# A change to a kernel

A Trainium2 kernel in raw Bass. Each change is traced through the code before it is run; then its result is given, and at the end why.

## The inputs

From the reference program:

~~~python
kernel_name = 'mk_adj_preln_d2_adj_512_1dd73d'
~~~

The reference program's inputs, by name, type and shape:

~~~text
x: float32 [128, 128, 512]
adj: float32 [128, 128, 128]
L0_gnn_W: float32 [8, 512, 64]
L0_gnn_b: float32 [8, 64]
L0_gnn_a_self: float32 [8, 64]
L0_gnn_a_neigh: float32 [8, 64]
L1_gnn_W1: float32 [1024, 512]
L1_gnn_b1: float32 [1024]
L1_gnn_gamma: float32 [1024]
L1_gnn_beta: float32 [1024]
L1_gnn_W2: float32 [512, 1024]
L1_gnn_b2: float32 [512]
~~~

## The kernel

This version passes the check below. Parts that the changes do not touch are left out, as marked.

~~~python
import concourse.bass as bass
from concourse import mybir
from contextlib import ExitStack
F32 = mybir.dt.float32
F32R = mybir.dt.float32r
ALU = mybir.AluOpType
ACT = mybir.ActivationFunctionType
X = mybir.AxisListType.X
P = 128
AHEAD = 4
UNROLL = 4
EPS = 1e-5
SLOPE = 0.2
ABSENT = -float(2 ** 36)
TINY = 1e-30
class Graph:
    def __init__(self, base, loop=None):
        self.base, self.loop = base, loop
    def plus(self, n):
        return Graph(self.base + n, self.loop)
    def within(self, total):
        return self.loop is not None or 0 <= self.base < total
    def slot(self, ring):
        return self.base % ring
    def has(self, back):
        return self.loop is not None or self.base >= back
    def count(self, back=0, per=1):
        n = (self.base + 1 - back) * per
        return n if self.loop is None else self.loop * (UNROLL * per) + n
    def uses(self, ring, per):
        n = (self.base // ring + 1) * per
        return n if self.loop is None else self.loop * (UNROLL // ring * per) + n
def turns(eng, turn, total, before={}):
    loops = (total - AHEAD - 2) // UNROLL
    for t in range(-AHEAD, 1):
        if t in before:
            before[t]()
        turn(Graph(t))
    with eng.Fori(0, loops) as k:
        for u in range(1, UNROLL + 1):
            turn(Graph(u, k))
    for t in range(1 + loops * UNROLL, total + 1):
        turn(Graph(t))
def gnn_two_layers(nc, x, adj2, W0T, b0, a_self, a_neigh, W1T, b1, gammaT, betaT, W2T, b2, out):
    NG, N, D = x.shape
    HEADS = a_self.shape[0]
    UN = D // HEADS
    DH = W1T.shape[1]
    DC, HC = D // P, DH // P
    HALF = 512
    HH = HEADS // 2
    CB = HC // 2
    UE = UN + 1
    D2 = D // 2
    EW = 2 * HEADS
    ctx = ExitStack()
    with ctx:
        def sb(name, shape, dt=F32):
            return ctx.enter_context(nc.sbuf_tensor(name, shape, dt))
        def sem(name):
            return ctx.enter_context(nc.semaphore(name))
        W0_hi, W0_lo = (sb(n, [P, DC, 2, D2 + EW], F32R) for n in ("W0_hi", "W0_lo"))
        W1_hi, W1_lo = (sb(n, [P, DC, DH], F32R) for n in ("W1_hi", "W1_lo"))
        W2_hi, W2_lo = (sb(n, [P, HC, D], F32R) for n in ("W2_hi", "W2_lo"))
        raw = sb("raw", [P, 4, 4 * HALF])
        ident = sb("ident", [P, P])
        ones = sb("ones", [P, P])
        halfpow = sb("halfpow", [P, 1])
        eps = sb("eps", [P, 1])
        neg_one = sb("neg_one", [P, 1])
        absent = sb("absent", [P, 1])
        b0_bc = sb("b0_bc", [P, D])
# ... lines 73 to 76 left out
        x_in = sb("x_in", [P, 4, D])
# ... lines 78 to 84 left out
        G = sb("G", [P, 4, N + 2])
# ... lines 86 to 89 left out
        mv0 = sb("mv0", [P, 2])
        mv1 = sb("mv1", [P, 2])
        mv2 = sb("mv2", [P, 2])
        ve0, ve1, ve2 = sb("ve0", [P, 1]), sb("ve1", [P, 1]), sb("ve2", [P, 1])
        rs0, rs1, rs2 = sb("rs0", [P, 1]), sb("rs1", [P, 1]), sb("rs2", [P, 1])
        nm0, nm1 = sb("nm0", [P, 1]), sb("nm1", [P, 1])
        nb0, nb1 = sb("nb0", [P, 1]), sb("nb1", [P, 1])
        xn = sb("xn", [P, D])
        h0 = sb("h0", [P, DC, 2, N], F32R)
        feats = sb("feats", [P, 2, HEADS, UE])
        e_blk = sb("e_blk", [P, 32])
        eT = sb("eT", [P, 32])
# ... lines 102 to 109 left out
        rden = sb("rden", [P, HEADS])
        x1 = sb("x1", [P, 2, D])
        h = sb("h", [P, 2, D])
        rest = sb("rest", [P, 2, D])
        hg_hi, hg_lo = sb("hg_hi", [P, D], F32R), sb("hg_lo", [P, D], F32R)
        r = sb("r", [P, DH])
        rT_hi, rT_lo = sb("rT_hi", [P, DH], F32R), sb("rT_lo", [P, DH], F32R)
        z = sb("z", [P, D])
        z_hi, z_lo = sb("z_hi", [P, D], F32R), sb("z_lo", [P, D], F32R)
        y = raw[:, 1, 0:2 * D].rearrange("p (s n) -> p s n", s=2)
        o_sc = raw[:, 1, 2 * D:3 * D]
        def bank(name, n=1):
            return ctx.enter_context(nc.psum_tensor(name, [P, n * HALF], F32))
# ... lines 123 to 125 left out
        p_ta = bank("p_ta")
        p_tb = bank("p_tb")
        p_fa = bank("p_fa")
        p_fb = bank("p_fb")
        p_G = p_tb[:, 0:N + 1]
        p_o = p_att[:, :].rearrange("p (b c) -> p b c", b=2)[:, :, 0:HH * UE].rearrange("p b (h u) -> p b h u", u=UE)
        s_in = [sem(f"s_in{i}") for i in range(4)]
        s_out = [sem(f"s_out{i}") for i in range(2)]
        s_vectors, s_small = sem("s_vectors"), sem("s_small")
        s_raw = [sem(f"s_raw{i}") for i in range(5)]
        k_ones, k_ident = sem("k_ones"), sem("k_ident")
        k_prod_self, k_prod_neigh, k_pulled, k_wa_hi, k_wa_lo, k_e_pad = (sem("k_" + n) for n in ("prod_self", "prod_neigh", "pulled", "wa_hi", "wa_lo", "e_pad"))
        k_hi, k_lo0, k_lo1, k_lo2 = sem("k_hi"), sem("k_lo0"), sem("k_lo1"), sem("k_lo2")
        k_sums, k_sums_sb, k_mean, k_mean_sb, k_cent = sem("k_sums"), sem("k_sums_sb"), sem("k_mean"), sem("k_mean_sb"), sem("k_cent")
        s_stats0, s_mv0, s_ve0, s_rs0, s_nm0, s_nb0, s_xn, s_xnT = (sem("s_" + n) for n in ("stats0", "mv0", "ve0", "rs0", "nm0", "nb0", "xn", "xnT"))
        s_h0_hi, s_h0_lo, s_feats, s_feats_sb = (sem("s_" + n) for n in ("h0_hi", "h0_lo", "feats", "feats_sb"))
        s_e_blk, s_es_low, s_eT, s_en_out, s_en_bc, s_u = (sem("s_" + n) for n in ("e_blk", "es_low", "eT", "en_out", "en_bc", "u"))
        s_absent, s_mask, s_max, s_neg_s, s_neg_m, s_shifts, s_att = (sem("s_" + n) for n in ("absent", "mask", "max", "neg_s", "neg_m", "shifts", "att"))
        s_exp, s_attT, s_attT_sb, s_o, s_rden, s_osc, s_x1 = (sem("s_" + n) for n in ("exp", "attT", "attT_sb", "o", "rden", "osc", "x1"))
        s_inc, s_sizes, s_row, s_cnt1, s_inv0, s_inv, s_beT, s_G, s_G_sb = (sem("s_" + n) for n in ("inc", "sizes", "row", "cnt1", "inv0", "inv", "beT", "G", "G_sb"))
        s_stats1, s_mv1, s_ve1, s_rs1, s_nm1, s_nb1, s_h, s_xh, s_rest = (sem("s_" + n) for n in ("stats1", "mv1", "ve1", "rs1", "nm1", "nb1", "h", "xh", "rest"))
        s_hg, s_hg_hi, s_hg_lo, s_w1, s_pre, s_r = (sem("s_" + n) for n in ("hg", "hg_hi", "hg_lo", "w1", "pre", "r"))
        s_stats2, s_mv2, s_ve2, s_rs2, s_rT, s_rT_hi, s_rT_lo = (sem("s_" + n) for n in ("stats2", "mv2", "ve2", "rs2", "rT", "rT_hi", "rT_lo"))
        s_w2, s_z, s_z_hi, s_z_lo, s_y, s_y_sb = (sem("s_" + n) for n in ("w2", "z", "z_hi", "z_lo", "y", "y_sb"))
        s_G_hi, s_G_lo = sem("s_G_hi"), sem("s_G_lo")
        en_rows = nc.dram_tensor("en_rows", [HEADS, N], F32, kind="Internal").ap()
        block = ctx.enter_context(nc.Block())
        W0v, W1v, W2v = (w.rearrange("(c p) n -> p c n", p=P) for w in (W0T, W1T, W2T))
        PIECES = [
# ... lines 155 to 160 left out
        def piece(n):
            return raw[:, n % 4, :].rearrange("p (c n) -> p c n", c=4)
        def as_laid(n):
            return piece(n) if n else raw[:, 0, :].rearrange("p (c b n) -> p c b n", c=4, b=2)
        SMALL = 5
        a_bc = h
        wa_raw = r[:, 0:2 * DC * HEADS].rearrange("p (a c n) -> p a c n", a=2, c=DC)
        prod_self = att[:, :, :].rearrange("p h n -> p (h n)")
        prod_neigh = [attT[:, :, :].rearrange("p h n -> p (h n)")[:, 0:D], attT[:, :, :].rearrange("p h n -> p (h n)")[:, D:2 * D],
                      rest[:, 0, :], rest[:, 1, :]]
        sums_sb, mean_sb = z, raw[:, 2, 0:D]
        @block.sync
        def _(sp):
            def load(g):
                if g.has(4):
                    sp.wait_ge(s_x1, g.count(4))
                    sp.wait_ge(s_inc, g.count(4))
                    sp.wait_ge(s_mask, g.count(4))
                    sp.wait_ge(s_row, g.count(4))
                s = g.slot(4)
                n = g.base if g.loop is None else g.loop * UNROLL + g.base
                sp.dma_start(x_in[:, s, :], x[bass.ds(n, 1), :, :].rearrange("a p d -> p (a d)")).then_inc(s_in[s], 16)
                sp.dma_start(adj_in[:, s, :, :], adj2[bass.ds(n, 1), :, :, :].rearrange("a p t n -> p (a t) n")).then_inc(s_in[s], 16)
            def load_piece(n):
                if n == 4:
                    sp.wait_ge(k_prod_self, DC)
                    sp.wait_ge(k_prod_neigh, DC)
                    sp.wait_ge(k_lo0, 1)
                sp.dma_start(piece(n), PIECES[n][0]).then_inc(s_raw[n], 16)
            def bc(v, n):
                return v.rearrange("(a n) -> a n", a=1).broadcast_to([P, n])
            load(Graph(0))
            load_piece(0)
            sp.dma_start(a_bc[:, 0, :], bc(a_self.rearrange("h u -> (h u)"), D)).then_inc(s_vectors, 16)
            sp.dma_start(a_bc[:, 1, :], bc(a_neigh.rearrange("h u -> (h u)"), D)).then_inc(s_vectors, 16)
            load_piece(1)
            load(Graph(1))
            sp.dma_start(gamma_beta[:, 0, :], gammaT).then_inc(s_small, 16)
            sp.dma_start(gamma_beta[:, 1, :], betaT).then_inc(s_small, 16)
            sp.dma_start(b0_bc[:, :], bc(b0.rearrange("h u -> (h u)"), D)).then_inc(s_small, 16)
            sp.dma_start(b1_bc[:, :], bc(b1, DH)).then_inc(s_small, 16)
            sp.dma_start(b2_bc[:, :], bc(b2, D)).then_inc(s_small, 16)
            load_piece(2)
            load_piece(3)
            load(Graph(2))
            load_piece(4)
            load(Graph(3))
            def turn(t):
                g = t.plus(4)
                if g.within(NG) and (g.loop is not None or g.base >= 4):
                    load(g)
                g = t.plus(2)
                if g.within(NG):
                    sp.wait_ge(s_eT, g.count())
                    for q in range(4):
                        sp.dma_start(en_rows[:, 32 * q:32 * (q + 1)], eT[32 * q:32 * q + HEADS, :]).then_inc(s_en_out, 16)
                    sp.wait_ge(s_en_out, g.count(per=64))
                    sp.dma_start(u[:, g.slot(2), :, :].rearrange("p h n -> p (h n)"),
                                 en_rows.rearrange("(a h) n -> a (h n)", a=1).broadcast_to([P, HEADS * N])).then_inc(s_en_bc, 16)
                g = t.plus(-1)
                if g.within(NG):
                    sp.wait_ge(s_y_sb, g.count())
                    n = g.base if g.loop is None else g.loop * UNROLL + g.base
                    sp.dma_start(out[bass.ds(n, 1), :, :].rearrange("a p d -> p (a d)"), y[:, g.slot(2), :]).then_inc(s_out[g.slot(2)], 16)
            turns(sp, turn, NG)
            for i in range(2):
                sp.wait_ge(s_out[i], 16 * (NG // 2))
        @block.gpsimd
        def _(pool):
            nc.gpsimd.memset(ident[:, :], 0.0).then_inc(k_ones, 1)
            nc.gpsimd.memset(ones[:, :], 1.0).then_inc(k_ones, 1)
            nc.gpsimd.memset(halfpow[:, :], -0.5).then_inc(k_ones, 1)
            nc.gpsimd.memset(eps[:, :], EPS).then_inc(k_ones, 1)
            nc.gpsimd.memset(neg_one[:, :], -1.0).then_inc(k_ones, 1)
# ... lines 235 to 240 left out
            def split_rest(n, his, lo):
                pool.wait_ge(k_hi, his)
                nc.gpsimd.tensor_tensor(PIECES[n][2], as_laid(n), PIECES[n][1], ALU.subtract).then_inc(lo, 1)
            def setup_w0():
                pool.wait_ge(s_raw[0], 16)
                pool.wait_ge(s_vectors, 32)
                for c in range(DC):
                    nc.gpsimd.tensor_tensor(prod_neigh[c], piece(0)[:, c, :], a_bc[:, 1, :], ALU.mult).then_inc(k_prod_neigh, 1)
                split_rest(0, 1, k_lo0)
            def setup_w2():
                for n in (3, 4):
                    split_rest(n, n + 1, k_lo2)
            def rstd(g, mv, ve, rs, s_mv, s_ve, s_rs, s_free, nm=None, s_nm=None):
                pool.wait_ge(s_mv, g.count())
                nc.gpsimd.tensor_tensor(ve[:, :], mv[:, 1:2], eps[:, :], ALU.add).then_inc(s_ve, 1)
                if g.has(1):
                    pool.wait_ge(s_free, g.count(1))
                if nm is not None:
                    nc.gpsimd.tensor_tensor(nm[:, :], mv[:, 0:1], neg_one[:, :], ALU.mult).then_inc(s_nm, 1)
                pool.wait_ge(s_ve, g.count())
                nc.gpsimd.tensor_tensor(rs[:, :], ve[:, :], halfpow[:, :], ALU.pow).then_inc(s_rs, 1)
            def shift(g, nm, rs, nb, s_nm, s_rs, s_nb):
                pool.wait_ge(s_nm, g.count())
                pool.wait_ge(s_rs, g.count())
                nc.gpsimd.tensor_tensor(nb[:, :], nm[:, :], rs[:, :], ALU.mult).then_inc(s_nb, 1)
            def turn(t):
                g = t.plus(4)
                if g.within(NG):
                    rstd(g, mv0, ve0, rs0, s_mv0, s_ve0, s_rs0, s_xn, nm0, s_nm0)
                    shift(g, nm0, rs0, nb0, s_nm0, s_rs0, s_nb0)
                g = t.plus(2)
                if g.within(NG):
                    pool.wait_ge(s_in[g.slot(4)], g.uses(4, 32))
                    if g.has(1):
                        pool.wait_ge(s_u, g.count(1))
                    nc.gpsimd.tensor_tensor(mask[:, :], ones[:, :], adj_in[:, g.slot(4), 0, :], ALU.subtract).then_inc(s_absent, 1)
                    pool.wait_ge(s_absent, g.count())
                    nc.gpsimd.tensor_tensor(mask[:, :], mask[:, :], absent[:, :].broadcast_to([P, N]), ALU.mult).then_inc(s_mask, 1)
                    pool.wait_ge(s_mask, g.count())
                    pool.wait_ge(s_en_bc, g.count(per=16))
                    nc.gpsimd.tensor_tensor(u[:, g.slot(2), :, :], u[:, g.slot(2), :, :],
                                            mask[:, :].unsqueeze(1).broadcast_to([P, HEADS, N]), ALU.add).then_inc(s_u, 1)
                g = t
                if g.within(NG):
                    rstd(g, mv2, ve2, rs2, s_mv2, s_ve2, s_rs2, s_z)
                g = t.plus(1)
                if g.within(NG):
                    if g.has(1):
                        pool.wait_ge(s_h, g.count(1))
                    pool.wait_ge(s_ve1, g.count())
                    nc.gpsimd.tensor_tensor(rs1[:, :], ve1[:, :], halfpow[:, :], ALU.pow).then_inc(s_rs1, 1)
                    shift(g, nm1, rs1, nb1, s_nm1, s_rs1, s_nb1)
                g = t.plus(2)
                if g.within(NG):
                    pool.wait_ge(s_inv, g.count())
                    if g.has(1):
                        pool.wait_ge(s_G, g.count(1))
                    nc.gpsimd.tensor_tensor(beT[:, 0:N], inc[:, g.slot(2), 1, :],
                                            inv[:, g.plus(-1).slot(4), 1:2].broadcast_to([P, N]), ALU.mult).then_inc(s_beT, 1)
                    nc.gpsimd.tensor_copy(beT[:, N:N + 1], adj_in[:, g.slot(4), 1, 0:1]).then_inc(s_row, 1)
                g = t.plus(1)
                if g.within(NG):
                    s = g.slot(2)
                    if g.has(2):
                        pool.wait_ge(s_y_sb, g.count(2))
                    pool.wait_ge(s_h, g.count())
                    pool.wait_ge(s_x1, g.count())
                    nc.gpsimd.tensor_tensor(rest[:, s, :], x1[:, s, :], h[:, s, :], ALU.add).then_inc(s_xh, 1)
                    if g.base == 0:
                        pool.wait_ge(s_small, SMALL * 16)
                    pool.wait_ge(s_xh, g.count())
                    nc.gpsimd.tensor_tensor(rest[:, s, :], rest[:, s, :], b2_bc[:, :], ALU.add).then_inc(s_rest, 1)
                g = t
                if g.within(NG):
                    pool.wait_ge(s_G_hi, g.count())
                    if g.has(1):
                        pool.wait_ge(s_y, g.count(1))
                    nc.gpsimd.tensor_tensor(G_lo[:, :], G[:, g.slot(4), 0:N], G_hi[:, :],
                                            ALU.subtract).then_inc(s_G_lo, 1)
                    pool.wait_ge(s_z_hi, g.count())
                    nc.gpsimd.tensor_tensor(z_lo[:, :], z[:, :], z_hi[:, :], ALU.subtract).then_inc(s_z_lo, 1)
            turns(pool, turn, NG, {-3: setup_w0, 0: setup_w2})
        @block.scalar
        def _(act):
            def rounded(n):
                act.wait_ge(s_raw[n], 16)
                if n >= 3:
                    act.wait_ge(k_cent, n - 2)
                nc.scalar.activation(PIECES[n][1], as_laid(n), ACT.Copy).then_inc(k_hi, 1)
            def copy_sums():
                act.wait_ge(k_sums, 1)
                nc.scalar.activation(sums_sb[0:2, :], p_w1a[0:2, :], ACT.Copy).then_inc(k_sums_sb, 1)
            def copy_means():
                act.wait_ge(k_mean, 2)
                act.wait_ge(k_lo1, 2)
                nc.scalar.activation(mean_sb, p_w1a[:, :], ACT.Copy, scale=1.0 / DH).then_inc(k_mean_sb, 1)
                nc.scalar.activation(t_bc[:, :], p_tb[:, :], ACT.Copy).then_inc(k_mean_sb, 1)
            rounded(0)
            def exps(g, half):
                act.wait_ge(s_shifts, g.count())
                if g.has(1):
                    act.wait_ge(s_attT, g.count(1))
                    act.wait_ge(s_att, g.count(1, per=2))
                for i in range(half * HH, (half + 1) * HH):
                    nc.scalar.activation(att[:, i, :], u[:, g.slot(2), i, :], ACT.Exp, bias=shifts[:, 0, i:i + 1])
                    last = nc.scalar.activation(att_low[:, i, :], u[:, g.slot(2), i, :], ACT.Exp, bias=shifts[:, 1, i:i + 1],
                                                scale=SLOPE)
                last.then_inc(s_exp, 1)
            def turn(t):
                g = t.plus(3)
                if g.within(NG):
                    act.wait_ge(s_xnT, g.count())
                    if g.has(1):
                        act.wait_ge(s_feats, g.count(1))
                    nc.scalar.activation(h0[:, :, 0, :], p_ta[:, :].rearrange("p (c n) -> p c n", n=N), ACT.Relu).then_inc(s_h0_hi, 1)
                if t.plus(1).within(NG):
                    exps(t.plus(1), 1)
                g = t
                if g.within(NG):
                    act.wait_ge(s_pre, g.count(per=2) - 1)
                    nc.scalar.activation(r[:, 0:HALF], r[:, 0:HALF], ACT.Relu).then_inc(s_r, 1)
                g = t.plus(4)
                if g.within(NG):
                    act.wait_ge(s_nb0, g.count())
                    if g.has(1):
                        act.wait_ge(s_xnT, g.count(1))
                    nc.scalar.activation(xn[:, :], x_in[:, g.slot(4), :], ACT.Identity, bias=nb0[:, :],
                                         scale=rs0[:, :]).then_inc(s_xn, 1)
                g = t
                if g.within(NG):
                    act.wait_ge(s_rT, g.count(per=2) - 1)
                    if g.has(1):
                        act.wait_ge(s_w2, g.count(1))
                    nc.scalar.activation(rT_hi[:, 0:HALF], p_ta[:, :], ACT.Copy).then_inc(s_rT_hi, 1)
                    act.wait_ge(s_pre, g.count(per=2))
                    nc.scalar.activation(r[:, HALF:DH], r[:, HALF:DH], ACT.Relu).then_inc(s_r, 1)
# ... lines 377 to 380 left out
                        act.wait_ge(s_o, g.count(1))
                    nc.scalar.activation(attT[:, :, :].rearrange("p h n -> p (h n)"), p_att[:, :],
                                         ACT.Copy).then_inc(s_attT_sb, 1)
                if t.base == -1:
                    copy_sums()
                if t.base == -1:
                    copy_means()
# ... lines 388 to 424 left out
            def setup_w1a():
                rounded(1)
            def setup_w1b():
                rounded(2)
            def setup_w2b():
                rounded(4)
            turns(act, turn, NG, {-2: setup_w1a, -1: setup_w1b, 0: setup_w2b})
        @block.vector
        def _(dve):
# ... lines 434 to 459 left out
            def rest_of(n):
                dve.wait_ge(k_hi, n + 1)
                nc.vector.tensor_tensor(PIECES[n][2], piece(n), PIECES[n][1], ALU.subtract).then_inc(k_lo1, 1)
            def centre(m):
                for c in range(CB):
                    last = nc.vector.scalar_tensor_tensor(
                        piece(3 + m)[:, c, :], piece(3 + m)[:, c, :], gamma_beta[:, 0, m * CB + c:m * CB + c + 1],
                        mean_sb, ALU.mult, ALU.subtract)
                last.then_inc(k_cent, 1)
            def larger(g, half):
                dve.wait_ge(s_exp, g.count(per=2) - 1 + half)
                heads = slice(half * HH, (half + 1) * HH)
                nc.vector.tensor_tensor(att[:, heads, :], att[:, heads, :], att_low[:, heads, :], ALU.max).then_inc(s_att, 1)
            def turn(t):
                g = t.plus(2)
                if g.within(NG):
                    dve.wait_ge(s_feats, g.count())
                    if g.base == 0:
                        dve.wait_ge(s_small, SMALL * 16)
                    if g.has(1):
                        dve.wait_ge(s_eT, g.count(1))
                        dve.wait_ge(s_shifts, g.count(1))
                    nc.vector.tensor_copy(e_blk[:, 0:EW], p_fa[:, D2:D2 + EW]).then_inc(s_e_blk, 1)
                    nc.vector.tensor_scalar(e_blk[:, EW:EW + HEADS], p_fa[:, D2 + HEADS:D2 + EW], SLOPE, None,
                                            ALU.mult).then_inc(s_es_low, 1)
                    if g.has(2):
                        dve.wait_ge(s_o, g.count(2))
                    for b, src in enumerate((p_fa, p_fb)):
                        nc.vector.tensor_tensor(feats[:, g.slot(2), b * HH:(b + 1) * HH, 0:UN],
                                                src[:, 0:D2].rearrange("p (h u) -> p h u", u=UN),
                                                b0_bc[:, b * D2:(b + 1) * D2].rearrange("p (h u) -> p h u", u=UN),
                                                ALU.add).then_inc(s_feats_sb, 1)
                        if b == 0:
                            dve.wait_ge(s_e_blk, g.count())
                            dve.wait_ge(s_es_low, g.count())
                            if g.has(1):
                                dve.wait_ge(s_en_bc, g.count(1, per=16))
                            if g.has(2):
                                dve.wait_ge(s_exp, g.count(2, per=2))
                            nc.vector.transpose(eT[:, :], e_blk[:, :]).then_inc(s_eT, 1)
                g = t.plus(3)
                if g.within(NG):
                    dve.wait_ge(s_h0_hi, g.count())
                    nc.vector.scalar_tensor_tensor(h0[:, :, 1, :], p_ta[:, :].rearrange("p (c n) -> p c n", n=N), 0.0, h0[:, :, 0, :],
                                                   ALU.max, ALU.subtract).then_inc(s_h0_lo, 1)
                g = t.plus(4)
                if g.within(NG):
                    dve.wait_ge(s_in[g.slot(4)], g.uses(4, 32))
                    nc.vector.bn_stats(st0[:, :], x_in[:, g.slot(4), :]).then_inc(s_stats0, 1)
                g = t
                if g.within(NG):
# ... lines 511 to 513 left out
                        dve.wait_ge(s_rT, g.count(1, per=2))
                    if g.plus(4).within(NG):
                        dve.wait_ge(s_stats0, g.plus(4).count())
                    nc.vector.scalar_tensor_tensor(r[:, 0:HALF], p_w1a[:, :], inv[:, g.slot(4), 0:1],
                                                   b1_bc[:, 0:HALF], ALU.mult, ALU.add).then_inc(s_pre, 1)
                elif t.plus(4).within(NG):
                    dve.wait_ge(s_stats0, t.plus(4).count())
                if t.plus(4).within(NG):
                    nc.vector.bn_aggr(mv0[:, :], st0[:, :]).then_inc(s_mv0, 1)
                if t.plus(1).within(NG):
                    larger(t.plus(1), 1)
                g = t.plus(2)
                if g.within(NG):
                    dve.wait_ge(s_in[g.slot(4)], g.uses(4, 32))
                    if g.has(2):
                        dve.wait_ge(s_G, g.count(2))
# ... lines 530 to 623 left out
                if t.plus(1).within(NG):
# ... lines 625 to 627 left out
                    if g.has(1):
                        dve.wait_ge(s_nb1, g.count(1))
                    nc.vector.tensor_scalar(ve1[:, :], mv1[:, 1:2], EPS, None, ALU.add).then_inc(s_ve1, 1)
                    nc.vector.tensor_scalar(nm1[:, :], mv1[:, 0:1], -1.0, None, ALU.mult).then_inc(s_nm1, 1)
                if t.base == -1:
                    dve.wait_ge(k_mean_sb, 2)
                    centre(0)
                    centre(1)
# ... lines 636 to 651 left out
        def _(pe):
# ... lines 653 to 667 left out
            def three(dst, hi, lo, w_hi, w_lo, first, final):
                mm(dst, hi, w_hi, start=first, stop=False)
                mm(dst, hi, w_lo, start=False, stop=False)
                return mm(dst, lo, w_hi, start=False, stop=final)
            def hidden(g, half, dst):
                for c in range(DC):
                    k = slice(c * P, (c + 1) * P)
                    n = slice(half * HALF, (half + 1) * HALF)
                    last = three(dst[:, :], hg_hi[:, k], hg_lo[:, k], W1_hi[:, c, n], W1_lo[:, c, n], c == 0, c == DC - 1)
                last.then_inc(s_w1, 1)
            def features(c, b):
                dst, n = ((p_fa, D2 + EW), (p_fb, D2))[b]
                return three(dst[:, 0:n], h0[:, c, 0, :], h0[:, c, 1, :], W0_hi[:, c, b, 0:n], W0_lo[:, c, b, 0:n], c == 0, c == DC - 1)
            def transposes(dst, src, s):
                for c in range(HALF // P):
                    last = nc.tensor.transpose(dst[:, c * P:(c + 1) * P], src[:, c * P:(c + 1) * P], ident[:, :])
                last.then_inc(s, 1)
            def turn(t):
                g = t
                if g.within(NG):
                    pe.wait_ge(s_hg_lo, g.count())
                    if g.has(1):
                        pe.wait_ge(s_z, g.count(1))
                    hidden(g, 0, p_w1a)
                    hidden(g, 1, p_w1b)
                    pe.wait_ge(s_r, g.count(per=2) - 1)
                    if g.plus(3).within(NG):
                        pe.wait_ge(s_h0_lo, g.plus(3).count())
                    transposes(p_ta, r[:, 0:HALF], s_rT)
                g = t.plus(-1)
                if g.within(NG):
# ... lines 699 to 713 left out
                if g.within(NG):
# ... lines 715 to 718 left out
                    if g.has(1):
                        pe.wait_ge(s_feats_sb, g.count(1, per=2))
                    for c in range(2):
                        features(c, 0)
                        features(c, 1)
                g = t.plus(1)
                if g.within(NG):
                    pe.wait_ge(s_attT_sb, g.count())
                    pe.wait_ge(s_feats_sb, g.count(per=2))
                    for i in range(HEADS):
                        last = mm(p_o[:, i // HH, i % HH, :], attT[:, i, :], feats[:, g.slot(2), i, :], start=True, stop=True)
# ... lines 730 to 734 left out
                if g.within(NG):
# ... lines 736 to 741 left out
                    for c in range(HC):
                        if c % CB == 0:
                            if g.base == 0:
                                pe.wait_ge(k_lo2, 1 + c // CB)
                            pe.wait_ge(s_rT_lo, g.count(per=2) - 1 + c // CB)
                        k = slice(c * P, (c + 1) * P)
                        last = three(p_w1a[:, :], rT_hi[:, k], rT_lo[:, k], W2_hi[:, c, :], W2_lo[:, c, :], c == 0, c == HC - 1)
                    last.then_inc(s_w2, 1)
                g = t.plus(1)
                if g.within(NG):
                    pe.wait_ge(s_h, g.count())
                    pe.wait_ge(s_G_sb, g.count())
# ... lines 754 to 758 left out
                    last.then_inc(s_hg, 1)
                g = t.plus(3)
                if g.within(NG):
                    features(2, 0)
                    features(2, 1)
                    features(3, 0)
                    features(3, 1).then_inc(s_feats, 1)
                g = t.plus(2)
                if g.within(NG):
                    pe.wait_ge(s_beT, g.count())
# ... lines 769 to 771 left out
                    if g.has(1):
                        pe.wait_ge(s_G_sb, g.count(1))
                    mm(p_G, inc[:, g.slot(2), 1, :], beT[:, :], start=True, stop=True).then_inc(s_G, 1)
                g = t.plus(4)
                if g.within(NG):
                    pe.wait_ge(s_xn, g.count())
                    if t.within(NG):
                        pe.wait_ge(s_rT_lo, t.count(per=2) - 1)
                    elif g.has(1):
                        pe.wait_ge(s_h0_lo, g.count(1))
                    transposes(p_ta, xn, s_xnT)
            def setup_w1():
                pe.wait_ge(k_lo1, 2)
                pe.wait_ge(k_mean_sb, 2)
            turns(pe, turn, NG, {-1: sums, 0: setup_w1})
_INS = ["x", "adj2", "W0T", "b0", "a_self", "a_neigh", "W1T", "b1", "gammaT", "betaT", "W2T", "b2"]
def kernel(x, adj, L0_gnn_W, L0_gnn_b, L0_gnn_a_self, L0_gnn_a_neigh, L1_gnn_W1, L1_gnn_b1, L1_gnn_gamma,
           L1_gnn_beta, L1_gnn_W2, L1_gnn_b2):
    import numpy as np
    import concourse.bacc as bacc
    from concourse.bass_utils import run_bass_kernel_spmd
    adj = np.asarray(adj)
    f = np.asarray(L0_gnn_W).shape[1]
    laid = {
        "x": x,
        "adj2": np.stack([adj, adj.transpose(0, 2, 1)], axis=2),
        "W0T": np.asarray(L0_gnn_W).transpose(1, 0, 2).reshape(f, -1),
        "b0": L0_gnn_b, "a_self": L0_gnn_a_self, "a_neigh": L0_gnn_a_neigh,
        "W1T": np.asarray(L1_gnn_W1).T, "b1": L1_gnn_b1,
        "gammaT": np.asarray(L1_gnn_gamma).reshape(-1, P).T, "betaT": np.asarray(L1_gnn_beta).reshape(-1, P).T,
        "W2T": np.asarray(L1_gnn_W2).T, "b2": L1_gnn_b2,
    }
    nc = bacc.Bacc("TRN2", target_bir_lowering=False, num_devices=1)
    arrays, args = {}, []
    for name in _INS:
        a = np.ascontiguousarray(laid[name])
        arrays[f"in_{name}"] = a
        args.append(nc.dram_tensor(f"in_{name}", a.shape, mybir.dt.from_np(a.dtype), kind="ExternalInput").ap())
    out = nc.dram_tensor("out", arrays["in_x"].shape, F32, kind="ExternalOutput").ap()
    gnn_two_layers(nc, *args, out)
    got = run_bass_kernel_spmd(nc, [arrays], core_ids=[0])
    return got.results[0]["out"]
~~~

## The check

Each version is built for the chip and then run in the instruction-level simulator with its race detector on. The run must end, and the outputs must be finite and agree with the reference within bounds. A version can fail by a data race, a semaphore race, a deadlock, NaN or inf, wrong values, a read of memory that it has not written, or a refusal by the build. The simulator fills memory that was never written with NaN and refuses most reads of bytes that still belong to an earlier tile.

## Change 1, to the kernel above

~~~diff
--- before.py
+++ after.py
@@ -41,7 +41,7 @@
             turn(Graph(u, k))
     for t in range(1 + loops * UNROLL, total + 1):
         turn(Graph(t))
-def gnn_two_layers(nc, x, adj2, W0T, b0, a_self, a_neigh, W1T, b1, gammaT, betaT, W2T, b2, out):
+def gnn_two_layers(nc, x, xT, adj2, W0T, b0, a_self, a_neigh, W1T, b1, gammaT, betaT, W2T, b2, out):
     NG, N, D = x.shape
     HEADS = a_self.shape[0]
     UN = D // HEADS
@@ -91,11 +91,12 @@
         mv1 = sb("mv1", [P, 2])
         mv2 = sb("mv2", [P, 2])
         ve0, ve1, ve2 = sb("ve0", [P, 1]), sb("ve1", [P, 1]), sb("ve2", [P, 1])
-        rs0, rs1, rs2 = sb("rs0", [P, 1]), sb("rs1", [P, 1]), sb("rs2", [P, 1])
-        nm0, nm1 = sb("nm0", [P, 1]), sb("nm1", [P, 1])
-        nb0, nb1 = sb("nb0", [P, 1]), sb("nb1", [P, 1])
-        xn = sb("xn", [P, D])
-        h0 = sb("h0", [P, DC, 2, N], F32R)
+        rs0, rs1, rs2 = sb("rs0", [P, 4]), sb("rs1", [P, 1]), sb("rs2", [P, 1])
+        nm1, nb1 = sb("nm1", [P, 1]), sb("nb1", [P, 1])
+        xT_in = sb("xT_in", [P, 2, DC, N])
+        mu_bc = sb("mu_bc", [P, N])
+        xc = sb("xc", [P, DC, N])
+        h0 = sb("h0", [P, 2, DC, 2, N], F32R)
         feats = sb("feats", [P, 2, HEADS, UE])
         e_blk = sb("e_blk", [P, 32])
         eT = sb("eT", [P, 32])
@@ -110,11 +111,11 @@
         rden = sb("rden", [P, HEADS])
         x1 = sb("x1", [P, 2, D])
         h = sb("h", [P, 2, D])
-        rest = sb("rest", [P, 2, D])
+        rest = raw[:, 2, DH:2 * DH].rearrange("p (s n) -> p s n", s=2)
         hg_hi, hg_lo = sb("hg_hi", [P, D], F32R), sb("hg_lo", [P, D], F32R)
-        r = sb("r", [P, DH])
+        r = raw[:, 2, 0:DH]
         rT_hi, rT_lo = sb("rT_hi", [P, DH], F32R), sb("rT_lo", [P, DH], F32R)
-        z = sb("z", [P, D])
+        z = raw[:, 1, 3 * D:4 * D]
         z_hi, z_lo = sb("z_hi", [P, D], F32R), sb("z_lo", [P, D], F32R)
         y = raw[:, 1, 0:2 * D].rearrange("p (s n) -> p s n", s=2)
         o_sc = raw[:, 1, 2 * D:3 * D]
@@ -130,6 +131,7 @@
         p_G = p_tb[:, 0:N + 1]
         p_o = p_att[:, :].rearrange("p (b c) -> p b c", b=2)[:, :, 0:HH * UE].rearrange("p b (h u) -> p b h u", u=UE)
         s_in = [sem(f"s_in{i}") for i in range(4)]
+        s_xT = [sem(f"s_xT{i}") for i in range(2)]
         s_out = [sem(f"s_out{i}") for i in range(2)]
         s_vectors, s_small = sem("s_vectors"), sem("s_small")
         s_raw = [sem(f"s_raw{i}") for i in range(5)]
@@ -137,7 +139,7 @@
         k_prod_self, k_prod_neigh, k_pulled, k_wa_hi, k_wa_lo, k_e_pad = (sem("k_" + n) for n in ("prod_self", "prod_neigh", "pulled", "wa_hi", "wa_lo", "e_pad"))
         k_hi, k_lo0, k_lo1, k_lo2 = sem("k_hi"), sem("k_lo0"), sem("k_lo1"), sem("k_lo2")
         k_sums, k_sums_sb, k_mean, k_mean_sb, k_cent = sem("k_sums"), sem("k_sums_sb"), sem("k_mean"), sem("k_mean_sb"), sem("k_cent")
-        s_stats0, s_mv0, s_ve0, s_rs0, s_nm0, s_nb0, s_xn, s_xnT = (sem("s_" + n) for n in ("stats0", "mv0", "ve0", "rs0", "nm0", "nb0", "xn", "xnT"))
+        s_stats0, s_mv0, s_ve0, s_rs0, s_mu_out, s_mu_bc, s_xc = (sem("s_" + n) for n in ("stats0", "mv0", "ve0", "rs0", "mu_out", "mu_bc", "xc"))
         s_h0_hi, s_h0_lo, s_feats, s_feats_sb = (sem("s_" + n) for n in ("h0_hi", "h0_lo", "feats", "feats_sb"))
         s_e_blk, s_es_low, s_eT, s_en_out, s_en_bc, s_u = (sem("s_" + n) for n in ("e_blk", "es_low", "eT", "en_out", "en_bc", "u"))
         s_absent, s_mask, s_max, s_neg_s, s_neg_m, s_shifts, s_att = (sem("s_" + n) for n in ("absent", "mask", "max", "neg_s", "neg_m", "shifts", "att"))
@@ -148,6 +150,7 @@
         s_stats2, s_mv2, s_ve2, s_rs2, s_rT, s_rT_hi, s_rT_lo = (sem("s_" + n) for n in ("stats2", "mv2", "ve2", "rs2", "rT", "rT_hi", "rT_lo"))
         s_w2, s_z, s_z_hi, s_z_lo, s_y, s_y_sb = (sem("s_" + n) for n in ("w2", "z", "z_hi", "z_lo", "y", "y_sb"))
         s_G_hi, s_G_lo = sem("s_G_hi"), sem("s_G_lo")
+        mu_row = nc.dram_tensor("mu_row", [1, N], F32, kind="Internal").ap()
         en_rows = nc.dram_tensor("en_rows", [HEADS, N], F32, kind="Internal").ap()
         block = ctx.enter_context(nc.Block())
         W0v, W1v, W2v = (w.rearrange("(c p) n -> p c n", p=P) for w in (W0T, W1T, W2T))
@@ -164,10 +167,10 @@
             return piece(n) if n else raw[:, 0, :].rearrange("p (c b n) -> p c b n", c=4, b=2)
         SMALL = 5
         a_bc = h
-        wa_raw = r[:, 0:2 * DC * HEADS].rearrange("p (a c n) -> p a c n", a=2, c=DC)
+        wa_raw = x1[:, 0, 0:2 * DC * HEADS].rearrange("p (a c n) -> p a c n", a=2, c=DC)
         prod_self = att[:, :, :].rearrange("p h n -> p (h n)")
         prod_neigh = [attT[:, :, :].rearrange("p h n -> p (h n)")[:, 0:D], attT[:, :, :].rearrange("p h n -> p (h n)")[:, D:2 * D],
-                      rest[:, 0, :], rest[:, 1, :]]
+                      u[:, 1, 0:HH, :].rearrange("p h n -> p (h n)"), u[:, 1, HH:HEADS, :].rearrange("p h n -> p (h n)")]
         sums_sb, mean_sb = z, raw[:, 2, 0:D]
         @block.sync
         def _(sp):
@@ -181,6 +184,12 @@
                 n = g.base if g.loop is None else g.loop * UNROLL + g.base
                 sp.dma_start(x_in[:, s, :], x[bass.ds(n, 1), :, :].rearrange("a p d -> p (a d)")).then_inc(s_in[s], 16)
                 sp.dma_start(adj_in[:, s, :, :], adj2[bass.ds(n, 1), :, :, :].rearrange("a p t n -> p (a t) n")).then_inc(s_in[s], 16)
+            def load_xT(g):
+                if g.has(2):
+                    sp.wait_ge(s_xc, g.count(2))
+                n = g.base if g.loop is None else g.loop * UNROLL + g.base
+                sp.dma_start(xT_in[:, g.slot(2), :, :],
+                             xT[bass.ds(n, 1), :, :, :].rearrange("a p c n -> p (a c) n")).then_inc(s_xT[g.slot(2)], 16)
             def load_piece(n):
                 if n == 4:
                     sp.wait_ge(k_prod_self, DC)
@@ -190,11 +199,13 @@
             def bc(v, n):
                 return v.rearrange("(a n) -> a n", a=1).broadcast_to([P, n])
             load(Graph(0))
+            load_xT(Graph(0))
             load_piece(0)
             sp.dma_start(a_bc[:, 0, :], bc(a_self.rearrange("h u -> (h u)"), D)).then_inc(s_vectors, 16)
             sp.dma_start(a_bc[:, 1, :], bc(a_neigh.rearrange("h u -> (h u)"), D)).then_inc(s_vectors, 16)
             load_piece(1)
             load(Graph(1))
+            load_xT(Graph(1))
             sp.dma_start(gamma_beta[:, 0, :], gammaT).then_inc(s_small, 16)
             sp.dma_start(gamma_beta[:, 1, :], betaT).then_inc(s_small, 16)
             sp.dma_start(b0_bc[:, :], bc(b0.rearrange("h u -> (h u)"), D)).then_inc(s_small, 16)
@@ -203,12 +214,13 @@
             load_piece(2)
             load_piece(3)
             load(Graph(2))
-            load_piece(4)
             load(Graph(3))
             def turn(t):
                 g = t.plus(4)
                 if g.within(NG) and (g.loop is not None or g.base >= 4):
                     load(g)
+                if g.within(NG) and (g.loop is not None or g.base >= 2):
+                    load_xT(g)
                 g = t.plus(2)
                 if g.within(NG):
                     sp.wait_ge(s_eT, g.count())
@@ -217,12 +229,20 @@
                     sp.wait_ge(s_en_out, g.count(per=64))
                     sp.dma_start(u[:, g.slot(2), :, :].rearrange("p h n -> p (h n)"),
                                  en_rows.rearrange("(a h) n -> a (h n)", a=1).broadcast_to([P, HEADS * N])).then_inc(s_en_bc, 16)
+                g = t.plus(4)
+                if g.within(NG):
+                    sp.wait_ge(s_mv0, g.count())
+                    sp.dma_start(mu_row.rearrange("a n -> n a"), mv0[:, 0:1]).then_inc(s_mu_out, 16)
+                    sp.wait_ge(s_mu_out, g.count(per=16))
+                    sp.dma_start(mu_bc[:, :], mu_row.broadcast_to([P, N])).then_inc(s_mu_bc, 16)
                 g = t.plus(-1)
                 if g.within(NG):
                     sp.wait_ge(s_y_sb, g.count())
                     n = g.base if g.loop is None else g.loop * UNROLL + g.base
                     sp.dma_start(out[bass.ds(n, 1), :, :].rearrange("a p d -> p (a d)"), y[:, g.slot(2), :]).then_inc(s_out[g.slot(2)], 16)
-            turns(sp, turn, NG)
+            def setup_last():
+                load_piece(4)
+            turns(sp, turn, NG, {-2: setup_last})
             for i in range(2):
                 sp.wait_ge(s_out[i], 16 * (NG // 2))
         @block.gpsimd
@@ -250,15 +270,11 @@
             def setup_w2():
                 for n in (3, 4):
                     split_rest(n, n + 1, k_lo2)
-            def rstd(g, mv, ve, rs, s_mv, s_ve, s_rs, s_free, nm=None, s_nm=None):
+            def rstd(g, mv, ve, rs, s_mv, s_ve, s_rs):
                 pool.wait_ge(s_mv, g.count())
                 nc.gpsimd.tensor_tensor(ve[:, :], mv[:, 1:2], eps[:, :], ALU.add).then_inc(s_ve, 1)
-                if g.has(1):
-                    pool.wait_ge(s_free, g.count(1))
-                if nm is not None:
-                    nc.gpsimd.tensor_tensor(nm[:, :], mv[:, 0:1], neg_one[:, :], ALU.mult).then_inc(s_nm, 1)
                 pool.wait_ge(s_ve, g.count())
-                nc.gpsimd.tensor_tensor(rs[:, :], ve[:, :], halfpow[:, :], ALU.pow).then_inc(s_rs, 1)
+                nc.gpsimd.tensor_tensor(rs, ve[:, :], halfpow[:, :], ALU.pow).then_inc(s_rs, 1)
             def shift(g, nm, rs, nb, s_nm, s_rs, s_nb):
                 pool.wait_ge(s_nm, g.count())
                 pool.wait_ge(s_rs, g.count())
@@ -266,8 +282,10 @@
             def turn(t):
                 g = t.plus(4)
                 if g.within(NG):
-                    rstd(g, mv0, ve0, rs0, s_mv0, s_ve0, s_rs0, s_xn, nm0, s_nm0)
-                    shift(g, nm0, rs0, nb0, s_nm0, s_rs0, s_nb0)
+                    if g.has(4):
+                        pool.wait_ge(s_feats_sb, g.count(4, per=2))
+                        pool.wait_ge(s_es_low, g.count(4))
+                    rstd(g, mv0, ve0, rs0[:, g.slot(4):g.slot(4) + 1], s_mv0, s_ve0, s_rs0)
                 g = t.plus(2)
                 if g.within(NG):
                     pool.wait_ge(s_in[g.slot(4)], g.uses(4, 32))
@@ -280,9 +298,19 @@
                     pool.wait_ge(s_en_bc, g.count(per=16))
                     nc.gpsimd.tensor_tensor(u[:, g.slot(2), :, :], u[:, g.slot(2), :, :],
                                             mask[:, :].unsqueeze(1).broadcast_to([P, HEADS, N]), ALU.add).then_inc(s_u, 1)
-                g = t
-                if g.within(NG):
-                    rstd(g, mv2, ve2, rs2, s_mv2, s_ve2, s_rs2, s_z)
+                g = t.plus(4)
+                if g.within(NG):
+                    pool.wait_ge(s_xT[g.slot(2)], g.uses(2, 16))
+                    pool.wait_ge(s_mu_bc, g.count(per=16))
+                    if g.has(1):
+                        pool.wait_ge(s_h0_lo, g.count(1))
+                    nc.gpsimd.tensor_tensor(xc[:, :, :], xT_in[:, g.slot(2), :, :],
+                                            mu_bc[:, :].unsqueeze(1).broadcast_to([P, DC, N]), ALU.subtract).then_inc(s_xc, 1)
+                g = t
+                if g.within(NG):
+                    if g.has(1):
+                        pool.wait_ge(s_z, g.count(1))
+                    rstd(g, mv2, ve2, rs2[:, :], s_mv2, s_ve2, s_rs2)
                 g = t.plus(1)
                 if g.within(NG):
                     if g.has(1):
@@ -347,25 +375,12 @@
                                                 scale=SLOPE)
                 last.then_inc(s_exp, 1)
             def turn(t):
-                g = t.plus(3)
-                if g.within(NG):
-                    act.wait_ge(s_xnT, g.count())
-                    if g.has(1):
-                        act.wait_ge(s_feats, g.count(1))
-                    nc.scalar.activation(h0[:, :, 0, :], p_ta[:, :].rearrange("p (c n) -> p c n", n=N), ACT.Relu).then_inc(s_h0_hi, 1)
                 if t.plus(1).within(NG):
                     exps(t.plus(1), 1)
                 g = t
                 if g.within(NG):
                     act.wait_ge(s_pre, g.count(per=2) - 1)
                     nc.scalar.activation(r[:, 0:HALF], r[:, 0:HALF], ACT.Relu).then_inc(s_r, 1)
-                g = t.plus(4)
-                if g.within(NG):
-                    act.wait_ge(s_nb0, g.count())
-                    if g.has(1):
-                        act.wait_ge(s_xnT, g.count(1))
-                    nc.scalar.activation(xn[:, :], x_in[:, g.slot(4), :], ACT.Identity, bias=nb0[:, :],
-                                         scale=rs0[:, :]).then_inc(s_xn, 1)
                 g = t
                 if g.within(NG):
                     act.wait_ge(s_rT, g.count(per=2) - 1)
@@ -381,6 +396,12 @@
                         act.wait_ge(s_o, g.count(1))
                     nc.scalar.activation(attT[:, :, :].rearrange("p h n -> p (h n)"), p_att[:, :],
                                          ACT.Copy).then_inc(s_attT_sb, 1)
+                g = t.plus(4)
+                if g.within(NG):
+                    act.wait_ge(s_xc, g.count())
+                    if g.has(2):
+                        act.wait_ge(s_feats, g.count(2))
+                    nc.scalar.activation(h0[:, g.slot(2), :, 0, :], xc[:, :, :], ACT.Relu).then_inc(s_h0_hi, 1)
                 if t.base == -1:
                     copy_sums()
                 if t.base == -1:
@@ -479,16 +500,18 @@
                     if g.has(1):
                         dve.wait_ge(s_eT, g.count(1))
                         dve.wait_ge(s_shifts, g.count(1))
-                    nc.vector.tensor_copy(e_blk[:, 0:EW], p_fa[:, D2:D2 + EW]).then_inc(s_e_blk, 1)
-                    nc.vector.tensor_scalar(e_blk[:, EW:EW + HEADS], p_fa[:, D2 + HEADS:D2 + EW], SLOPE, None,
-                                            ALU.mult).then_inc(s_es_low, 1)
+                    dve.wait_ge(s_rs0, g.count())
+                    scale = rs0[:, g.slot(4):g.slot(4) + 1]
+                    nc.vector.tensor_scalar(e_blk[:, 0:EW], p_fa[:, D2:D2 + EW], scale, None, ALU.mult).then_inc(s_e_blk, 1)
+                    nc.vector.tensor_scalar(e_blk[:, EW:EW + HEADS], p_fa[:, D2 + HEADS:D2 + EW], scale, SLOPE,
+                                            ALU.mult, ALU.mult).then_inc(s_es_low, 1)
                     if g.has(2):
                         dve.wait_ge(s_o, g.count(2))
                     for b, src in enumerate((p_fa, p_fb)):
-                        nc.vector.tensor_tensor(feats[:, g.slot(2), b * HH:(b + 1) * HH, 0:UN],
-                                                src[:, 0:D2].rearrange("p (h u) -> p h u", u=UN),
-                                                b0_bc[:, b * D2:(b + 1) * D2].rearrange("p (h u) -> p h u", u=UN),
-                                                ALU.add).then_inc(s_feats_sb, 1)
+                        nc.vector.scalar_tensor_tensor(feats[:, g.slot(2), b * HH:(b + 1) * HH, 0:UN],
+                                                       src[:, 0:D2].rearrange("p (h u) -> p h u", u=UN), scale,
+                                                       b0_bc[:, b * D2:(b + 1) * D2].rearrange("p (h u) -> p h u", u=UN),
+                                                       ALU.mult, ALU.add).then_inc(s_feats_sb, 1)
                         if b == 0:
                             dve.wait_ge(s_e_blk, g.count())
                             dve.wait_ge(s_es_low, g.count())
@@ -497,11 +520,6 @@
                             if g.has(2):
                                 dve.wait_ge(s_exp, g.count(2, per=2))
                             nc.vector.transpose(eT[:, :], e_blk[:, :]).then_inc(s_eT, 1)
-                g = t.plus(3)
-                if g.within(NG):
-                    dve.wait_ge(s_h0_hi, g.count())
-                    nc.vector.scalar_tensor_tensor(h0[:, :, 1, :], p_ta[:, :].rearrange("p (c n) -> p c n", n=N), 0.0, h0[:, :, 0, :],
-                                                   ALU.max, ALU.subtract).then_inc(s_h0_lo, 1)
                 g = t.plus(4)
                 if g.within(NG):
                     dve.wait_ge(s_in[g.slot(4)], g.uses(4, 32))
@@ -514,10 +532,13 @@
                         dve.wait_ge(s_rT, g.count(1, per=2))
                     if g.plus(4).within(NG):
                         dve.wait_ge(s_stats0, g.plus(4).count())
+                        dve.wait_ge(s_ve0, g.plus(4).count(1))
                     nc.vector.scalar_tensor_tensor(r[:, 0:HALF], p_w1a[:, :], inv[:, g.slot(4), 0:1],
                                                    b1_bc[:, 0:HALF], ALU.mult, ALU.add).then_inc(s_pre, 1)
                 elif t.plus(4).within(NG):
                     dve.wait_ge(s_stats0, t.plus(4).count())
+                    if t.plus(4).has(1):
+                        dve.wait_ge(s_ve0, t.plus(4).count(1))
                 if t.plus(4).within(NG):
                     nc.vector.bn_aggr(mv0[:, :], st0[:, :]).then_inc(s_mv0, 1)
                 if t.plus(1).within(NG):
@@ -629,6 +650,11 @@
                         dve.wait_ge(s_nb1, g.count(1))
                     nc.vector.tensor_scalar(ve1[:, :], mv1[:, 1:2], EPS, None, ALU.add).then_inc(s_ve1, 1)
                     nc.vector.tensor_scalar(nm1[:, :], mv1[:, 0:1], -1.0, None, ALU.mult).then_inc(s_nm1, 1)
+                g = t.plus(4)
+                if g.within(NG):
+                    dve.wait_ge(s_h0_hi, g.count())
+                    nc.vector.scalar_tensor_tensor(h0[:, g.slot(2), :, 1, :], xc[:, :, :], 0.0, h0[:, g.slot(2), :, 0, :],
+                                                   ALU.max, ALU.subtract).then_inc(s_h0_lo, 1)
                 if t.base == -1:
                     dve.wait_ge(k_mean_sb, 2)
                     centre(0)
@@ -675,9 +701,9 @@
                     n = slice(half * HALF, (half + 1) * HALF)
                     last = three(dst[:, :], hg_hi[:, k], hg_lo[:, k], W1_hi[:, c, n], W1_lo[:, c, n], c == 0, c == DC - 1)
                 last.then_inc(s_w1, 1)
-            def features(c, b):
+            def features(g, c, b):
                 dst, n = ((p_fa, D2 + EW), (p_fb, D2))[b]
-                return three(dst[:, 0:n], h0[:, c, 0, :], h0[:, c, 1, :], W0_hi[:, c, b, 0:n], W0_lo[:, c, b, 0:n], c == 0, c == DC - 1)
+                return three(dst[:, 0:n], h0[:, g.slot(2), c, 0, :], h0[:, g.slot(2), c, 1, :], W0_hi[:, c, b, 0:n], W0_lo[:, c, b, 0:n], c == 0, c == DC - 1)
             def transposes(dst, src, s):
                 for c in range(HALF // P):
                     last = nc.tensor.transpose(dst[:, c * P:(c + 1) * P], src[:, c * P:(c + 1) * P], ident[:, :])
@@ -691,8 +717,8 @@
                     hidden(g, 0, p_w1a)
                     hidden(g, 1, p_w1b)
                     pe.wait_ge(s_r, g.count(per=2) - 1)
-                    if g.plus(3).within(NG):
-                        pe.wait_ge(s_h0_lo, g.plus(3).count())
+                    if g.has(1):
+                        pe.wait_ge(s_rT_lo, g.count(1, per=2))
                     transposes(p_ta, r[:, 0:HALF], s_rT)
                 g = t.plus(-1)
                 if g.within(NG):
@@ -719,8 +745,8 @@
                     if g.has(1):
                         pe.wait_ge(s_feats_sb, g.count(1, per=2))
                     for c in range(2):
-                        features(c, 0)
-                        features(c, 1)
+                        features(g, c, 0)
+                        features(g, c, 1)
                 g = t.plus(1)
                 if g.within(NG):
                     pe.wait_ge(s_attT_sb, g.count())
@@ -747,6 +773,9 @@
                         k = slice(c * P, (c + 1) * P)
                         last = three(p_w1a[:, :], rT_hi[:, k], rT_lo[:, k], W2_hi[:, c, :], W2_lo[:, c, :], c == 0, c == HC - 1)
                     last.then_inc(s_w2, 1)
+                g = t.plus(3)
+                if g.within(NG):
+                    features(g, 2, 0)
                 g = t.plus(1)
                 if g.within(NG):
                     pe.wait_ge(s_h, g.count())
@@ -759,10 +788,9 @@
                     last.then_inc(s_hg, 1)
                 g = t.plus(3)
                 if g.within(NG):
-                    features(2, 0)
-                    features(2, 1)
-                    features(3, 0)
-                    features(3, 1).then_inc(s_feats, 1)
+                    features(g, 2, 1)
+                    features(g, 3, 0)
+                    features(g, 3, 1).then_inc(s_feats, 1)
                 g = t.plus(2)
                 if g.within(NG):
                     pe.wait_ge(s_beT, g.count())
@@ -772,19 +800,11 @@
                     if g.has(1):
                         pe.wait_ge(s_G_sb, g.count(1))
                     mm(p_G, inc[:, g.slot(2), 1, :], beT[:, :], start=True, stop=True).then_inc(s_G, 1)
-                g = t.plus(4)
-                if g.within(NG):
-                    pe.wait_ge(s_xn, g.count())
-                    if t.within(NG):
-                        pe.wait_ge(s_rT_lo, t.count(per=2) - 1)
-                    elif g.has(1):
-                        pe.wait_ge(s_h0_lo, g.count(1))
-                    transposes(p_ta, xn, s_xnT)
             def setup_w1():
                 pe.wait_ge(k_lo1, 2)
                 pe.wait_ge(k_mean_sb, 2)
             turns(pe, turn, NG, {-1: sums, 0: setup_w1})
-_INS = ["x", "adj2", "W0T", "b0", "a_self", "a_neigh", "W1T", "b1", "gammaT", "betaT", "W2T", "b2"]
+_INS = ["x", "xT", "adj2", "W0T", "b0", "a_self", "a_neigh", "W1T", "b1", "gammaT", "betaT", "W2T", "b2"]
 def kernel(x, adj, L0_gnn_W, L0_gnn_b, L0_gnn_a_self, L0_gnn_a_neigh, L1_gnn_W1, L1_gnn_b1, L1_gnn_gamma,
            L1_gnn_beta, L1_gnn_W2, L1_gnn_b2):
     import numpy as np
@@ -794,6 +814,7 @@
     f = np.asarray(L0_gnn_W).shape[1]
     laid = {
         "x": x,
+        "xT": np.asarray(x).transpose(0, 2, 1).reshape(len(x), -1, P, np.asarray(x).shape[1]).transpose(0, 2, 1, 3),
         "adj2": np.stack([adj, adj.transpose(0, 2, 1)], axis=2),
         "W0T": np.asarray(L0_gnn_W).transpose(1, 0, 2).reshape(f, -1),
         "b0": L0_gnn_b, "a_self": L0_gnn_a_self, "a_neigh": L0_gnn_a_neigh,
~~~

### Trace

1. The hunks in order.
   - Signature, `_INS`, `laid`: new input `xT`.
   - Buffers: `rs0` becomes [P,4]; `nm0`, `nb0`, `xn` go; `xT_in`, `mu_bc`, `xc` arrive; `h0` gets two slots. `rest` and `r` move to raw slot 2, `z` to raw slot 1.
   - Semaphores: `s_xT[2]`, `s_mu_out`, `s_mu_bc`, `s_xc` replace `s_nm0`, `s_nb0`, `s_xn`, `s_xnT`. DRAM `mu_row` is new.
   - Setup aliases: `wa_raw` moves to `x1`, two `prod_neigh` parts to `u[:,1]`.
   - SP: `load_xT`, the mean round trip, `load_piece(4)` moved to -2.
   - Pool: `rstd` loses its free wait; `xc` is computed.
   - ACT: `xn` goes, the `h0` hi write moves. DVE: `rs0` scales scores and features; h0 lo moves to the end of the turn.
   - PE: `features` takes g, one call moves up, the xn transposes go, the `p_ta` wait changes.

2. Shapes and space. `D`=512, `DH`=1024, `DC`=4, `N`=128. The host array is (NG,D,N), then (NG,4,128,N), then (NG,128,4,N), so row p of block c is feature cP+p, the layout the transposes gave. Bytes per partition: -2048 (xn), +4096 (h0), -4096 (rest), -4096 (r), -2048 (z), +4096 (xT_in), +512 (mu_bc), +2048 (xc), and a few bytes of scalars: about 1.5 KiB less. Semaphores stay near 100 of the 256 on the core, of which some are reserved.

3. Arithmetic. `rs0` is positive, so relu(rs·(x-mu)) = rs·relu(x-mu). Node n is a column of `h0` and a partition of `p_fa`, so a [P,1] scale on the product is right. Bias follows the scale through `ALU.mult, ALU.add`; the low score is multiplied by scale and SLOPE. The DVE operands are one PSUM tensor, one SBUF tensor and a pointer scalar, which is legal. `e_blk` carries the scaled scores on.

4. Can `mu_row` be overwritten while the earlier broadcast still reads it? SP waits only `s_mv0` of g. Graph 0: `s_mv0`=1, store, `s_mu_out`=16, broadcast, `s_mu_bc`=16, pool xc(0), ACT `s_h0_hi`=1, DVE h0_lo(0) at the end of turn -4. Only after that does DVE run `bn_aggr` for graph 1 in turn -3. Thus `s_mv0`=2 implies that broadcast 0 has landed. The same chain covers `mu_bc` and the DMA's read of `mv0`; the pool read of `mv0` is closed by the new `s_ve0` wait. The store precedes the broadcast by a full completion wait.

5. `ve0` lost the `s_rs0` wait inside `shift`. Is its rewrite ordered after the pow that reads it? pow(g-1) precedes xc(g-1) on the pool queue, each core keeps its own partitions, and `s_mv0`(g) follows xc(g-1) by step 4. Ordered. For `ve2`, the DVE z(g-1) uses `rs2` before the later mv2.

6. `rs0` slots: graph 4 reuses slot 0 after `s_feats_sb` ≥ 2 and `s_es_low` ≥ 1, graph 0's counts. The DVE reader waits `s_rs0`. In the loop both bases advance alike.

7. `xc` and `h0`. xc(g) waits `s_h0_lo`(g-1), which follows the ACT read through `s_h0_hi`. h0(g) waits `s_feats`(g-2), issued by PE one turn earlier, so the two-slot reuse is closed. `features` of t+3 needs `s_h0_lo`; the printed wait for it in the hidden matmul's transposes has been removed. Features of graph 0 at turn -3 had no printed wait before them either, so it sits in the lines left out ahead of the first `features` call; those lines are not printed.

8. `s_xT`: graph 5 in loop 0 gives base 5, slot 1, (5//2+1)*16=48, after graphs 1, 3, 5. Load g waits `s_xc`(g-2), which had waited on that slot's count, so one DMA is in flight per semaphore.

9. A cycle in turn t? DVE emits mv0(t+4) mid turn; SP, after `s_eT`(t+2) from earlier in the same DVE turn, makes mu_bc; pool makes xc; ACT makes h0_hi after its work on t and t+1; DVE waits near its end. SP's `load` needs x1(t), and `load_xT` needs xc(t+2), both from earlier turns. Pool's xc needs h0_lo(t+3), from the previous turn. Turn -4 is clear: SP issues the mean before `load_piece(4)`, which waits on pool's setup at -3. `sums` at -1 gets piece 4, issued before SP turn -2. In turn -1, ACT emits h0_hi(3) before `copy_sums`, while DVE waits h0_hi(3) before `k_mean_sb`. No cycle.

10. `p_ta` now holds only the first-half transposes in the turns. `s_rT_lo` of g-1, per=2, covers the DVE residue read, and that residue depends on the ACT hi copy. The early `features(g,2,0)` continues an open group in its own bank `p_fa` with start false, and no reader comes before `s_feats`.

11. Setup aliases. `u[:,1]` is first written by SP for graph 1 after `s_eT`=2, which needs features built with the pulled weights. `x1` and `h` are first written for graph 0 in turn -1, later than the first features.

12. `z` over piece 1: `copy_sums` waits only `k_sums`. Is the DVE residue read of piece 1 finished? ACT passes `s_xc`(3) first, hence mv0(3) of DVE turn -1. `o_sc` for graph 0 already overwrote piece 1 in that turn in the passing code, so the residue read precedes it, and likely `mv0(3)` too; its call is in lines left out. `z` is rewritten only in turn 0, after the means.

13. `rest` over piece 2: pool writes rest(0) in turn -1 after `s_h` and `s_x1`. ACT rounds piece 2 before its turn -1. The call of `rest_of(2)` is in lines left out; if it stands with DVE's setup before turn -1, `s_h` and `s_x1` cover it. `r` over `mean_sb` is first written by DVE in turn 0, after its own `centre` and behind its wait on `s_w1`, which PE raises only after `s_hg_lo`, an increment that DVE makes after `centre`.

14. The store `mu_row.rearrange("a n -> n a")` has 128 elements of 4 bytes with a last dim of size 1. It is slow but names each element once; nothing printed forbids it.

15. No printed line gives a fault. The riskiest new accesses are `rest` over piece 2, dependent on an unprinted placement, and `mu_row`, closed by `dve.wait_ge(s_h0_hi, g.count())` ahead of the next `bn_aggr`. The forecast is a pass, with some risk of a data race in setup.

Verdict before the run: it passes the check (chance of passing: 79 in 100).

### Result

The version passed the check. It also gave the right result on a Trainium2 chip.

## Why change 1 passed

A near version deadlocked:

~~~text
DeadlockException: Deadlock detected!
simulate(): machine quiescent with 10 timeline(s) still parked — deadlock:
  Core 0: ACT waits for PL, PL waits for SP, SP waits for DVE, DVE waits for ACT.
  The program has branches, so an instruction said to be still to come may never run.
  Core 0: ACT is stuck at I-1003 (Activation, kernel.py:403): s_xc (Sem138) is 0 and must be >= 1. PL I-418 (TensorTensor, kernel.py:306) would add 1, but PL is stuck at it; 11 more instructions would add to it.
[cut]
~~~

From that version to this one:

~~~diff
--- before.py
+++ after.py
@@ -215,5 +215,4 @@
             load_piece(3)
             load(Graph(2))
-            load_piece(4)
             load(Graph(3))
             def turn(t):
@@ -242,5 +241,7 @@
                     n = g.base if g.loop is None else g.loop * UNROLL + g.base
                     sp.dma_start(out[bass.ds(n, 1), :, :].rearrange("a p d -> p (a d)"), y[:, g.slot(2), :]).then_inc(s_out[g.slot(2)], 16)
-            turns(sp, turn, NG)
+            def setup_last():
+                load_piece(4)
+            turns(sp, turn, NG, {-2: setup_last})
             for i in range(2):
                 sp.wait_ge(s_out[i], 16 * (NG // 2))
~~~

The place that could most easily have broken is SP's start. The mean trip is new: SP stores `mv0[:, 0:1]` and fills `mu_bc` inside its turn -4, and Pool's first `xc` waits for `s_mu_bc`. ACT's first `h0` write waits for `s_xc`, and DVE ends turn -4 on `dve.wait_ge(s_h0_hi, g.count())`.

`load_piece(4)` waits for `k_prod_self`, `k_prod_neigh` and `k_lo0`. The last two come from Pool's `setup_w0` at -3, after Pool's turn -4. In the near version that load stood before `turns(sp, turn, NG)`, so SP could not reach the mean trip.

The message shows this ring: "ACT waits for PL, PL waits for SP, SP waits for DVE, DVE waits for ACT", with `s_xc` at 0. SP's wait for DVE is likely the one on `k_prod_self`, whose producer is not printed. With `{-2: setup_last}`, SP runs turns -4 and -3 first, so the other engines leave turn -4 and reach their setup.

In the kernel before the change the early load was harmless: no printed wait of turn -4 needed an SP turn. SP's first result inside a turn was `s_en_bc`, in turn -2. The rule is from the code (in-order queues with waits) and from the message.

The trace in hindsight. Step 9 decided it: "SP issues the mean before `load_piece(4)`, which waits on pool's setup at -3". It names Pool's share of the wait; the near version's message names the DVE share.

Recounted: the buffers change by -1536 bytes plus 4 for scalars; graph 5 waits for 48 on slot 1; graph 4 waits for 2 and 1.

Left-out lines carry parts of steps 5 (use of `rs2`), 7 (the wait before `features`), 11, 12 (`o_sc` over piece 1) and 13 (place of `rest_of(2)`). The pass of the race detector settles these doubts for this run, and the chip gave the right result.

To carry over. When a change makes an engine's first turn depend on work that a DMA-issuing queue does inside its own turns, check every wait that this queue meets before those turns, and whether its producers stand behind the same first turn.
